# A change to a kernel

A Trainium2 kernel in raw Bass. Each change is traced through the code before it is run; then its result is given, and at the end why.

## The inputs

From the reference program:

~~~python
kernel_name = 'mk_adaln_attn_ffn_d1_seqx_r4_05c4d5'
~~~

The reference program's inputs, by name, type and shape:

~~~text
x: float32 [2, 1024, 256]
cond_1024: float32 [2, 256]
L0_cond_gate_w: float32 [768, 4]
L0_cond_gate_b: float32 [4]
L0_cond_time_w: float32 [256, 8]
L0_cond_time_b: float32 [8]
L0_cond_ew1: float32 [4, 256, 1024]
L0_cond_eb1: float32 [4, 1024]
L0_cond_ew2: float32 [4, 1024, 256]
L0_cond_eb2: float32 [4, 256]
L0_cond_sw1: float32 [256, 1024]
L0_cond_sb1: float32 [1024]
L0_cond_sw2: float32 [1024, 256]
L0_cond_sb2: float32 [256]
L0_attn_w_qkv: float32 [768, 256]
L0_attn_w_proj: float32 [256, 256]
L0_cond2_conv_b: float32 [256]
L0_cond2_Wp: float32 [256, 128]
L0_cond2_bp: float32 [128]
L0_cond2_Ws: float32 [256, 64]
L0_cond2_bs: float32 [64]
L0_cond2_A_log: float32 [64]
L0_cond2_dt_log: float32 [64]
L0_cond2_Wo: float32 [64, 256]
L0_cond2_bo: float32 [256]
L0_ffn_Wr: float32 [256, 8]
L0_ffn_br: float32 [8]
L0_ffn_W1: float32 [8, 256, 1024]
L0_ffn_W2: float32 [8, 1024, 256]
~~~

## The kernel

This version passes the check below. Parts that the changes do not touch are left out, as marked.

~~~python
from contextlib import ExitStack
import concourse.bass as bass
from concourse import mybir
F32 = mybir.dt.float32
F32R = mybir.dt.float32r
BF16 = mybir.dt.bfloat16
I32 = mybir.dt.int32
ALU = mybir.AluOpType
ACT = mybir.ActivationFunctionType
AX = mybir.AxisListType.X
P = 128
NB, L, C = 2, 1024, 256
CK = C // P
T = NB * L
LT = L // P
TT = T // P
FF = 1024
FC = FF // P
NE, TOPK = 4, 2
STEPS = NB * (1 + TOPK)
QUADS = STEPS * FC // 4
QB = QUADS // NB
H, D = 16, 16
HG = 4
GROUPS = NB * H // HG
# ... lines 26 to 32 stand in the diff
REGION = [(0, L3), (L3, 2 * L3), (2 * L3, L)]
CUTS = [[(max(a, 512 * t) - 512 * t, min(z, 512 * t + 512) - 512 * t, r)
         for r, (a, z) in enumerate(REGION) if max(a, 512 * t) < min(z, 512 * t + 512)] for t in range(2)]
Q_PART = (0, 0, 1)
K_PART = (0, 1, 0)
TERMS = len(Q_PART)
LANE = 64
STACKED = TERMS * D
LOADS = 2 * TERMS
UNITS = HG * LT
QK_AT = [(1, 15), (1, 23), (2, 15), (2, 23)]
VALUES_AFTER = [5, 6] + [2 * v + 4 for v in range(2, LT + LT)]
FIRST_VALUES_AFTER = [7, 8, 9, 10] + [2 * v + 4 for v in range(4, LT + LT)]
TURN_AFTER = [3, 4]
EARLY = 7
RMS_EPS = 1.1920928955078125e-07
NORM_EPS = 1e-12
def layer_kernel(nc, a, out):
    with ExitStack() as ctx:
        def sem(name):
            return ctx.enter_context(nc.semaphore(name))
        base = -(-nc.sbuf_base // 64) * 64
        ARENA = 204 * 1024
        ctx.enter_context(nc.sbuf_tensor("arena", [P, ARENA // 4], F32))
        cursor = [base]
        def sb(name, shape, dt, at=None):
            size = 1
            for s in shape[1:]:
                size *= s
            size *= 2 if dt == BF16 else 4
            if at is None:
                at = cursor
            off = at[0]
            at[0] = off + -(-size // 32) * 32
            assert at[0] <= base + ARENA, (name, at[0] - base - ARENA)
            return nc.alloc_sbuf_tensor_at(name, shape, dt, offset=off)
# ... lines 69 to 80 left out
        eb2_col = sb("eb2_col", [P, CK, NE], F32)
        sb2_col = sb("sb2_col", [P, CK], F32)
        b1_col = sb("b1_col", [P, STEPS * FC], F32)
        convb_col = sb("convb_col", [P, CK], F32)
        bp_b = sb("bp_b", [P, 1], F32)
        bp_c = sb("bp_c", [P, 1], F32)
        bs_col = sb("bs_col", [P, 1], F32)
        wp_sb = sb("wp_sb", [P, CK, 2 * N], F32)
        ws_sb = sb("ws_sb", [P, CK, N], F32)
        wo_sb = sb("wo_sb", [P, C], F32)
        bo_col = sb("bo_col", [P, CK], F32)
        bo_at = cursor[0]
        bo_wide = sb("bo_wide", [P, CK, P], F32)
        bo_high = sb("bo_high", [2, C], F32R, [bo_at])
        bo_part = sb("bo_part", [2, C], F32, [bo_at])
        bo_row = sb("bo_row", [2, C], F32)
        bo_split = sb("bo_split", [2, C], F32R)
        ones_r = sb("ones_r", [2, P], F32R)
        wowr = sb("wowr", [P, NB, RE], F32)
        blr_row = sb("blr_row", [P, RE], F32)
        wr_sb = sb("wr_sb", [P, CK, RE], F32)
# ... lines 102 to 107 stand in the diff
        iota_start = sb("iota_start", [P, TW + 1], F32)
        iota_lane = sb("iota_lane", [P, P], F32)
        iota_tile = sb("iota_tile", [P, TILES], F32)
        pick_row = sb("pick_row", [NB, NB, P], F32)
        piece_sum = sb("piece_sum", [P, CK, NB, 4], F32)
        region_w = sb("region_w", [P, 5, CK, NE], F32)
        sil = sb("sil", [P, 3, CK, NB], F32)
        gs = sb("gs", [NB, 12, 8], F32)
        gsc = sb("gsc", [NB, 12], F32)
        picked = sb("picked", [P, NB, 8], F32)
        scale_col = sb("scale_col", [P, QUADS, 3], F32)
        eb2w = sb("eb2w", [P, CK, NB, NE], F32)
        bias_col = sb("bias_col", [P, CK, NB, 3], F32)
        expert_i = sb("expert_i", [1, NB, TOPK], I32)
        decay = sb("decay", [P, 7], F32)
        route = sb("route", [P, TT, RE], F32)
        prob = sb("prob", [P, TT], F32)
        v_inv2 = sb("v_inv2", [P, TT, H], F32)
        token_s = sb("token_s", [P, TILES], I32)
        act_warm = sb("act_warm", [1, 1], F32)
        prob_s = sb("prob_s", [P, TILES], F32)
        tile_i = sb("tile_i", [P, TILES], I32)
        stage = cursor[0]
        at = [stage]
# ... lines 132 to 155 left out
        at = [x_at[0]]
        parts = [sb(f"parts_{i}", [P, 2, L], F32R, at) for i in range(2)]
        assert at[0] <= x_at[1]
        at = [y_at]
# ... lines 160 to 166 left out
        at = [after_x]
# ... lines 168 to 175 left out
        at = [wq_at]
        y_r = sb("y_r", [P, LT, HG], F32, at)
        y_d = sb("y_d", [P, LT, HG], F32, at)
        ctx_tm = sb("ctx_tm", [P, TT, C], F32, at)
        ctxT = [sb(f"ctxT_{i}", [P, 2, CK, P], F32, at) for i in range(2)]
        after_b = at[0]
        WE = 16384
        top = base + ARENA - RE * WE
        w_all = sb("w_all", [P, RE, CK * FF + FC * C], F32, [top])
        spare = (base + ARENA - after_b) // WE
        at = [stage]
        x2T = sb("x2T", [P, CK, T], F32, at)
        convT = sb("convT", [P, CK, T], F32, at)
        woT = sb("woT", [P, CK, P], F32, [at[0]])
        lane_hot = sb("lane_hot", [P, TT, P], F32R, at)
        tile_hot = sb("tile_hot", [P, TT, 3, TW], F32R, at)
        under_route = -(-(at[0] - top) // WE)
        x3_tm = sb("x3_tm", [P, TT, C], F32, [stage + 16384])
        at = [split_at + 16384]
        gate_b = sb("gate_b", [P, L], F32, at)
        gate_e = sb("gate_e", [P, L], F32, at)
        gate_c = sb("gate_c", [P, L], F32, at)
# ... lines 198 to 205 stand in the diff
        sl = sb("sl", [P, TT], F32, at)
        past = sb("past", [P, TT, TW + 1], F32, at)
        in_tile = sb("in_tile", [P, TT, TW], F32, at)
        tile_of = sb("tile_of", [P, TT], F32, at)
# ... lines 210 to 217 stand in the diff
        x2s = [sb(f"x2s_{i}", [P, C], F32, at) for i in range(2)]
        xsT_hi = [sb(f"xsT_hi{i}", [P, CK, P], F32R, at) for i in range(2)]
        xsT_lo = [sb(f"xsT_lo{i}", [P, CK, P], F32R, at) for i in range(2)]
        fh = [sb(f"fh_{i}", [P, FF], F32, at) for i in range(2)]
        w1b_at = at[0] - 4 * FF
        fhT_hi = sb("fhT_hi", [P, FC, P], F32R, at)
        fhT_lo = sb("fhT_lo", [P, FC, P], F32R, at)
        fo = [sb(f"fo_{i}", [P, C], F32, at) for i in range(2)]
        assert at[0] <= top
        at = [w1b_at]
        w1b_hi = sb("w1b_hi", [P, 2, CK * 512], F32R, at)
        w1b_lo = sb("w1b_lo", [P, 2, CK * 512], F32R, at)
        assert at[0] <= top
        psum = ctx.enter_context(nc.psum_tensor("psum", [P, 8, 512], F32))
        def bank(i):
            return psum[:, i, :]
        def setup_bank(m):
            return bank((4, 5, 6, 7, 3, 0, 1, 2, 2, 3, 0, 1)[m])
        def qkv_bank(i):
# ... lines 237 to 244 stand in the diff
        x3_d = nc.dram_tensor("x3_d", [T, C], F32).ap()
        x2_d = nc.dram_tensor("x2_d", [T, C], F32).ap()
        x3_rows = x3_d.rearrange("(b n i p) c -> n p b i c", b=NB, n=2, p=P)
        out_rows = out.rearrange("b l c -> (b l) c")
        x_first = sem("x_first")
        x_in = [sem(f"x_in{b}") for b in range(NB)]
        const_in = sem("const_in")
        wproj_in = sem("wproj_in")
        b1_in = sem("b1_in")
        bias_in = sem("bias_in")
        late_in = sem("late_in")
        consts_made = sem("consts_made")
        ones_made = sem("ones_made")
        pool_step = sem("pool_step")
        setup_filled = sem("setup_filled")
        hi_out = sem("hi_out")
        lo_out = sem("lo_out")
        gate_read = sem("gate_read")
        gate_logits = sem("gate_logits")
        gate_exp = sem("gate_exp")
# ... lines 265 to 320 left out
        neg_abs = sem("neg_abs")
        soft_log = sem("soft_log")
        soft_exp = sem("soft_exp")
        tanh_done = sem("tanh_done")
        state_out = sem("state_out")
        wo_turned = sem("wo_turned")
        wo_out = sem("wo_out")
        wowr_made = sem("wowr_made")
        wowr_out = sem("wowr_out")
        wowr_base = sem("wowr_base")
        bo_ready = sem("bo_ready")
        bo_spread = sem("bo_spread")
        x3_made = sem("x3_made")
        x3_out = sem("x3_out")
        logits_made = sem("logits_made")
        logits_out = sem("logits_out")
        route_done = sem("route_done")
        onehot_done = sem("onehot_done")
        ranks_made = sem("ranks_made")
        rstep = sem("rstep")
# ... lines 341 to 346 stand in the diff
        xs_in = [sem(f"xs_in{i}") for i in range(2)]
        xs_turned = sem("xs_turned")
        x_hi_out = sem("x_hi_out")
        x_lo_out = sem("x_lo_out")
        w1_hi = sem("w1_hi")
        w1_split = sem("w1_split")
        w1_used = sem("w1_used")
        w2_hi = sem("w2_hi")
        w2_split = sem("w2_split")
        w2_used = sem("w2_used")
        fh_out = sem("fh_out")
        fh_turned = sem("fh_turned")
        fhT_hi_out = sem("fhT_hi_out")
        fhT_lo_out = sem("fhT_lo_out")
        fo_out = sem("fo_out")
        x2_stored = sem("x2_stored")
        rows_base = sem("rows_base")
        x2s_in = [sem(f"x2s_in{i}") for i in range(2)]
        out_stored = [sem(f"out_stored{i}") for i in range(2)]
        def wide(ap, axis, n):
            v = ap.unsqueeze(axis)
            shape = list(v.shape)
            shape[axis] = n
            return v.to_broadcast(shape)
        def after(eng, s, value):
            if not isinstance(value, int) or value > 0:
# ... lines 373 to 396 left out
        def steps(eng, step):
            for s in range(RE - 2):
                step(s, s % 2, s // 2)
            with eng.Fori((RE - 2) // 2, (TILES - 3) // 2) as m:
                step(2 * m, 0, m)
                step(2 * m + 1, 1, m)
            for s in range(TILES - 3, TILES - 1):
                step(s, s % 2, s // 2)
        def is_tile(s):
            return not isinstance(s, int) or 0 <= s < TILES
# ... lines 407 to 420 left out
        def _(sp):
            def load_x(i0, i1, done):
                sp.dma_start(x_tm[:, i0:i1, :], a["x"].rearrange("b (i p) c -> p (b i) c", p=P)[:, i0:i1, :])\
                    .then_inc(done, 16)
            chosen = {}
            def load_pair(s, i, k):
                n = 4 * s + 2 * i + k
                after(sp, w_split, 2 * n - 2)
# ... lines 429 to 435 left out
                sp.dma_start(raw1[k][:], w1.rearrange("(k p) f -> p k f", p=P)[:, :, bass.ds(f0, 2 * P)])\
                    .then_inc(raw_in[k], 16)
                sp.dma_start(raw2[k][:], w2.rearrange("(f p) c -> p f c", p=P)[:, bass.ds(f0 // P, 2), :])\
                    .then_inc(raw_in[k], 16)
            def store_parts(b, k):
                u = 4 * b + k
                sp.wait_ge(part_lo, 2 * u + 2 if b == 0 else 8 + k + 1)
                sp.dma_start(parts_d[b, k].rearrange("s p n -> p s n"), parts[u % 2][:].bitcast(F32))\
# ... lines 444 to 449 left out
            sp.dma_start(qkv_raw[:], a["w_qkv"].rearrange("(r p) c -> p r c", p=P)).then_inc(wproj_in, 16)
            sp.dma_start(proj_raw[:], a["w_proj"].rearrange("(r p) c -> p r c", p=P)).then_inc(wproj_in, 16)
            for k in range(2):
                load_pair(0, 1, k)
            for dst, src in ((eb2_col[:, 0, :], a["eb2"][:, 0:P].rearrange("e p -> p e")),
                             (eb2_col[:, 1, :], a["eb2"][:, P:C].rearrange("e p -> p e")),
                             (sb2_col[:], col(a["sb2"]))):
                sp.dma_start(dst, src, allow_slow_non_contiguous=True).then_inc(bias_in, 16)
            sp.wait_ge(wowr_base, 1)
            for dst, src in late_consts:
                sp.dma_start(dst, src, allow_slow_non_contiguous=True).then_inc(late_in, 16)
            def choose(s):
                if s % 3:
                    b, k = s // 3, s % 3 - 1
                    chosen[s] = sp.value_load(expert_i[0:1, b, k:k + 1], min_val=0, max_val=NE - 1)
            def load_b1(s):
                src = a["eb1"][bass.ds(chosen[s], 1), :].rearrange("e f -> (e f)") if s % 3 else a["sb1"]
                sp.dma_start(b1_col[:, s * FC:(s + 1) * FC], col(src),
                             allow_slow_non_contiguous=True).then_inc(b1_in, 16)
            sp.wait_ge(experts_known, 1)
# ... lines 470 to 485 left out
            def load_stacks(g):
# ... lines 487 to 489 left out
                if g == 0:
                    sp.wait_ge(turned, 8)
                elif g >= 2:
                    sp.wait_ge(scored, HG * LT * (g - 1))
                for kk, (stack, order) in enumerate(((q_stack, Q_PART), (k_stack, K_PART))):
                    if g < 2 or hg % 2 == 0:
                        u = 4 * b + cq + 2 * kk
                        sp.wait_ge(parts_out[u % 2], 16 * (u // 2 + 1))
                    for t, s in enumerate(order):
                        src = parts_d[b, cq + 2 * kk, s, r, :].rearrange("(j l d) n -> l d j n", l=2, d=D)
                        for lane in range(2):
                            row = LANE * lane + D * t
                            sp.dma_start(stack[g % 2][row:row + D, :, :].bitcast(F32), src[lane])\
                                .then_inc(stack_in[g % 2], 16)
            def load_expert(e):
                at_e = w_all[:, RE - 1 - e, :]
                sp.dma_start(at_e[:, 0:CK * FF].rearrange("p (k f) -> p k f", k=CK),
                             a["W1"][e].rearrange("(k p) f -> p k f", p=P)).then_inc(expert_in[e], 16)
                sp.dma_start(at_e[:, CK * FF:].rearrange("p (f c) -> p f c", f=FC),
                             a["W2"][e].rearrange("(f p) c -> p f c", p=P)).then_inc(expert_in[e], 16)
            load_stacks(0)
            sp.wait_ge(unit_done, 2 * FC * STEPS)
            for g in range(1, GROUPS):
                load_stacks(g)
                if 2 <= g <= 3:
                    for k in range(2):
                        store_parts(1, 2 * g - 4 + k)
                if g == 3:
                    for e in range(spare):
                        load_expert(e)
            for b in range(NB):
                sp.wait_ge(x2_done, (b + 1) * LT // 2)
                sp.dma_start(x2_d[b * L:(b + 1) * L, :].rearrange("(i p) c -> p i c", p=P),
                             x_tm[:, b * LT:(b + 1) * LT, :]).then_inc(x2_stored, 16)
            sp.wait_ge(proj_made, TT // 2)
            sp.wait_ge(ctxT_out, TT // 2)
            for e in range(spare, RE - under_route):
                if e == 4:
                    sp.wait_ge(x3_stored, 16 * 2 * NB)
                load_expert(e)
            sp.wait_ge(tokens_known, 1)
            for i in range(2):
                sp.wait_ge(xs_in[i], 16)
            sp.wait_ge(x2s_in[0], 16)
            for e in range(RE - under_route, RE):
                load_expert(e)
            sp.wait_ge(x2_stored, 16 * NB)
            for i in range(2):
                sp.wait_ge(out_stored[i], 16 * ((TILES + 1 - i) // 2))
        @block.gpsimd
        def _(pool):
            steps = [0]
            def link(ins):
                steps[0] += 1
                ins.then_inc(pool_step, 1)
# ... lines 545 to 556 stand in the diff
            pool.iota(iota_e[:], pattern=[[1, RE]], base=0, channel_multiplier=0,
                      allow_small_or_imprecise_dtypes=True)
            pool.iota(iota_tok[:], pattern=[[P, TT]], base=0, channel_multiplier=0,
                      allow_small_or_imprecise_dtypes=True)
            pool.iota(iota_start[:], pattern=[[P, TW + 1]], base=0, channel_multiplier=0,
# ... lines 562 to 568 stand in the diff
            def split_quad(q):
                for k in range(4):
                    u = 4 * q + k
                    pair, j = k // 2, k % 2
                    if j == 0:
                        pool.wait_ge(raw_in[pair], 32 * (q + 1))
                    after(pool, unit_done, 2 * u - 6)
                    pool.sem_inc(pool_passed, 1)
                    r1, r2 = raw1[pair][:, :, j * P:(j + 1) * P], raw2[pair][:, j, :]
                    pool.tensor_copy(w1h[k][:], r1)
                    pool.tensor_copy(w2h[k][:], r2).then_inc(w_part, 1)
                    pool.wait_ge(w_part, u + 1)
                    pool.tensor_tensor(w1l[k][:], r1, w1h[k][:].bitcast(F32), ALU.subtract).then_inc(w1_ready, 1)
                    pool.tensor_tensor(w2l[k][:], r2, w2h[k][:].bitcast(F32), ALU.subtract)\
                        .then_inc(w_split, 1)
            split_quad(0)
            with pool.Fori(1, QUADS) as q:
                split_quad(q)
            pool.wait_ge(unit_done, 2 * FC * STEPS)
            for i in range(2):
                pool.memset(v_ones[i][:, :, :, D:VW], 0.0).then_inc(v_base, 1)
# ... lines 590 to 610 left out
            pool.tensor_copy(ones_r[:], ones[0:2, :])
# ... lines 612 to 616 left out
            pool.tensor_tensor(bo_split[:], bo_row[:], bo_part[:], ALU.subtract).then_inc(bo_ready, 1)
            pool.wait_ge(bo_ready, 3)
            pool.tensor_copy(bo_wide[:], wide(bo_col[:], 2, P)).then_inc(bo_spread, 1)
# ... lines 620 to 624 left out
            pool.wait_ge(tokens_known, 1)
            pool.wait_ge(x2_stored, 16 * NB)
            pool.wait_ge(x3_stored, 16 * 2 * NB)
            def gather(dst, src, s, done):
                pool.indirect_dma_start(out=dst, out_offset=None, in_=src[:, :],
                                        in_offset=bass.IndirectOffsetOnAxis(ap=token_s[:, s:s + 1], axis=0),
                                        bounds_check=T - 1, oob_is_err=False).then_inc(done, 16)
# ... lines 632 to 641 left out
            for s in range(TILES):
                if s + 1 < TILES:
                    load_x2(s + 1)
                if s + 3 < TILES:
                    load_x3(s + 3)
                pool.wait_ge(fo_out, s + 1)
                pool.indirect_dma_start(out=out_rows,
                                        out_offset=bass.IndirectOffsetOnAxis(ap=token_s[:, s:s + 1], axis=0),
                                        in_=fo[s % 2][:], in_offset=None,
                                        bounds_check=T - 1, oob_is_err=False).then_inc(out_stored[s % 2], 16)
        @block.scalar
        def _(act):
            act.dma_start(b1_col[:, 0:FC], col(a["sb1"]), allow_slow_non_contiguous=True).then_inc(b1_in, 16)
            for dst, src in ((cond_col[:, 0, :], a["cond"][:, 0:P].rearrange("b p -> p b")),
# ... lines 656 to 660 left out
                act.dma_start(dst, src, allow_slow_non_contiguous=True).then_inc(const_in, 16)
            def hi_parts(m):
                act.wait_ge(setup_filled, m + 1)
                src = setup_bank(m)
                if m < 8:
                    b, c, t = m // 4, m % 2, m // 2 % 2
                    for n, (x0, x1, r) in enumerate(CUTS[t]):
                        ins = act.activation(x_hi[b][:, c, 512 * t + x0:512 * t + x1], src[:, x0:x1], ACT.Copy,
# ... lines 669 to 671 left out
                if m < 10:
                    dst = wq_h[:, m - 8, 0:512]
                else:
                    src = src.rearrange("p (k r) -> p k r", k=CK)
                    dst = wq_h[:, :, 512:768] if m == 10 else projT[:]
                act.copy(dst, src).then_inc(hi_out, 1)
# ... lines 678 to 706 left out
            def exp_unit(g, u):
# ... lines 708 to 712 left out
                act.activation(pexp[mt % 2][:, 2 * j:2 * j + 2, 512 * h:512 * h + 512],
                               psum[:, 2 * r:2 * r + 2, :], ACT.Exp, scale=D ** -0.5)\
# ... lines 715 to 829 left out
            def gelu_tile(s, i):
                act.wait_ge(w1_used, 2 * s + 2)
                after(act, fh_turned, s - 1)
                act.activation(fh[i][:].rearrange("p (h n) -> p h n", h=2),
                               psum[:, 2 * i:2 * i + 2, :], ACT.Gelu).then_inc(fh_out, 1)
            def w1_hi_parts(s, e):
                if isinstance(s, int) and s < RE:
                    act.wait_ge(expert_in[s], 32)
                for h in range(2):
                    if not isinstance(s, int) or s > 2:
# ... lines 840 to 842 left out
                    act.copy(split_quarter(w1b_hi if isinstance(s, int) and s == 1 else w_hi, h), quarter(e, h))\
# ... lines 844 to 871 left out
            act.activation(act_warm[:], ones[0:1, 0:1], ACT.Gelu)
# ... lines 873 to 881 left out
        def _(dve):
            def chain(s):
                n = [0]
                def link(ins):
                    n[0] += 1
                    ins.then_inc(s, 1)
                    dve.wait_ge(s, n[0])
                return link
            def stt(out, in0, scalar, in1, op0, op1):
                return dve.scalar_tensor_tensor(out=out, in0=in0, scalar=scalar, in1=in1, op0=op0, op1=op1)
            def lo_part(m):
                dve.wait_ge(hi_out, m + 1)
                src = setup_bank(m)
                if m < 8:
                    c = slice(512 * (m // 2 % 2), 512 * (m // 2 % 2) + 512)
                    dst, hi = x_lo[m // 4][:, m % 2, c], x_hi[m // 4][:, m % 2, c]
                elif m < 10:
                    dst, hi = wq_l[:, m - 8, 0:512], wq_h[:, m - 8, 0:512]
                else:
                    src = src.rearrange("p (k r) -> p k r", k=CK)
                    dst, hi = wq_l[:, :, 512:768], wq_h[:, :, 512:768]
                dve.tensor_tensor(dst, src, hi.bitcast(F32), ALU.subtract).then_inc(lo_out, 1)
# ... lines 904 to 913 left out
            def region_weights():
                dve.wait_ge(const_in, 16 * CONSTS)
                link(dve.tensor_scalar(region_w[:, 3], by_group[:, 0], 1.0 / L, None, ALU.mult))
                link(stt(region_w[:, 0], by_group[:, 1], 1.0 / (L - L3), region_w[:, 3], ALU.mult, ALU.add))
                link(stt(region_w[:, 1], by_group[:, 2], 1.0 / (L - L3), region_w[:, 3], ALU.mult, ALU.add))
                stt(region_w[:, 2], by_group[:, 2], 1.0 / (L - L3), region_w[:, 0], ALU.mult, ALU.add)\
# ... lines 920 to 927 left out
            def gate_shift():
# ... lines 929 to 933 left out
                dve.tensor_scalar(gs[:, 5, 0:NE], gs[:, 0, 0:NE], gsc[:, 0:1], None, ALU.subtract)\
# ... lines 935 to 940 left out
            def gate_top(k):
                left = gs[:, 7 if k == 0 else 10, 0:NE]
                link(dve.tensor_reduce(gsc[:, 3 + k:4 + k], left, AX, ALU.max))
                link(dve.tensor_scalar(gs[:, 11, 0:NE], left, gsc[:, 3 + k:4 + k], None, ALU.is_equal))
                link(stt(gs[:, 11, 0:NE], gs[:, 11, 0:NE], -8.0, iota_e[0:NB, 0:NE], ALU.mult, ALU.add))
                link(dve.tensor_reduce(gsc[:, 5 + k:6 + k], gs[:, 11, 0:NE], AX, ALU.min))
                link(dve.tensor_scalar(gs[:, 8 + k, 0:NE], gs[:, 11, 0:NE], gsc[:, 5 + k:6 + k], None,
                                       ALU.is_equal))
                if k == 0:
                    link(stt(gs[:, 10, 0:NE], gs[:, 8, 0:NE], -2.0, left, ALU.mult, ALU.add))
            def gate_row():
# ... lines 952 to 956 left out
                stt(gs[:, 5, 4:8], gs[:, 9, 0:NE], gs[:, 5, 1:2], gs[:, 10, 0:NE], ALU.mult, ALU.add)\
# ... lines 958 to 963 left out
            def gate_scales():
                for q in range(2):
                    for r, left_out in ((0, 2.0), (1, 1.0)):
                        stt(by_pass[:, :, 1:3, q, r], picked[:, :, 2:4], left_out, picked[:, :, 0:2],
                            ALU.not_equal, ALU.mult)
                    dve.tensor_copy(by_pass[:, :, 1:3, q, 2], picked[:, :, 0:2])
            def gate_biases():
                dve.wait_ge(bias_in, 16 * 3)
                link(dve.tensor_tensor(eb2w[:], wide(eb2_col[:], 2, NB), wide(picked[:, :, 4:8], 1, CK), ALU.mult))
# ... lines 973 to 978 left out
                for b in range(NB):
                    ins = dve.tensor_tensor(bias_col[:, :, b, :], bias_col[:, :, b, :], wide(sb2_col[:], 2, 3),
# ... lines 981 to 1010 left out
            def split_quad(q, between=None, turns_from=None, setup=None, units=range(8)):
                for k in units:
# ... lines 1013 to 1023 left out
                    for x0, x1, r in cuts:
                        ins = stt(hl[k % 4][:, x0:x1], hid[k % 4][:, x0:x1], w[r],
                                  hh[k % 4][:, x0:x1].bitcast(F32), ALU.mult, ALU.subtract)
# ... lines 1027 to 1031 left out
            def y_out(b):
                for n in range(4):
# ... lines 1034 to 1036 left out
                    for x0, x1, r in CUTS[t]:
                        ins = stt(y_lo[:, c, 512 * t + x0:512 * t + x1], y[:, x0:x1],
                                  bias_col[:, c, b, r:r + 1],
                                  y_hi[:, c, 512 * t + x0:512 * t + x1].bitcast(F32), ALU.add, ALU.subtract)
# ... lines 1041 to 1065 left out
            def inverse_root():
# ... lines 1067 to 1069 left out
                nlink(dve.tensor_scalar(r[:].bitcast(I32), r[:].bitcast(I32), -1.0, float(0x5f3759df),
# ... lines 1071 to 1076 left out
            def norm(b, n):
# ... lines 1078 to 1082 left out
                dve.tensor_tensor(qk, qk, wide(scale, 3, D), ALU.mult)\
                    .then_inc(normed, 1)
            def second_part(w):
                dve.wait_ge(part_hi, w + 1)
                c = slice(512 * (w % 2), 512 * (w % 2) + 512)
                dve.tensor_tensor(parts[w // 2 % 2][:, 1, c], bank(0 if w % 2 else 2),
                                  parts[w // 2 % 2][:, 0, c].bitcast(F32), ALU.subtract).then_inc(part_lo, 1)
# ... lines 1090 to 1106 left out
            def split_parts(k):
                r = pair(("qk", k, 0))
                src = psum[:, 2 * r:2 * r + 2, :]
# ... lines 1110 to 1112 left out
                plink(dve.tensor_copy(hi, src))
                dve.tensor_tensor(lo, src, hi.bitcast(F32), ALU.subtract).then_inc(part_lo, 1)
# ... lines 1115 to 1119 left out
            def finish_group(b, hg):
                g = (H // HG) * b + hg
                after(dve, ctx_done, g)
                for h in range(2):
# ... lines 1124 to 1128 left out
                    dve.tensor_tensor(y_tm[:, i4], y[:, :, :, 0:D], wide(y_r[:, i4, :], 3, D), ALU.mult)\
# ... lines 1130 to 1140 left out
                dve.tensor_tensor(y_dot[:], v, wide(y_d[:], 3, D), ALU.mult).then_inc(post_step, 1)
                dve.wait_ge(post_step, 6 * g + 6)
                dve.tensor_tensor(ctx_tm[:, bass.ds(b * LT, LT), bass.ds(hg * HG * D, HG * D)].rearrange(
                    "p i (j d) -> p i j d", d=D), y_tm[:], y_dot[:], ALU.subtract).then_inc(ctx_done, 1)
# ... lines 1145 to 1163 left out
            def past_tap(b):
                dve.wait_ge(x2T_out, 4 * b + 4)
                for c in range(CK):
                    s = slice(b * L + 1, (b + 1) * L)
                    ins = stt(convT[:, c, s], x2T[:, c, b * L:(b + 1) * L - 1], cond_col[:, c, 0:1],
# ... lines 1169 to 1186 left out
            for n in range(2):
                c = slice(512 * n, 512 * n + 512)
                dve.wait_ge(seq_made, n + 3)
                link(dve.tensor_scalar(gate_b[:, c], bank(n), bp_b[:, 0:1], None, ALU.add))
                stt(gate_e[:, c], gate_b[:, c], -1.0, gate_b[:, c], ALU.mult, ALU.min).then_inc(neg_abs, 1)
            dve.wait_ge(decay_e, 2)
            link(stt(decay[:, 4:6], decay[:, 0:2], 0.0, decay[:, 2:4], ALU.max, ALU.add))
            link(dve.tensor_tensor(decay[:, 6:7], decay[:, 4:5], decay[:, 5:6], ALU.mult))
            link(dve.tensor_scalar(decay[:, 6:7], decay[:, 6:7], -1.0, 1.0, ALU.mult, ALU.add))
            for n in range(2):
                c = slice(512 * n, 512 * n + 512)
                dve.wait_ge(soft_log, n + 1)
                link(stt(gate_b[:, c], gate_b[:, c], 0.0, gate_e[:, c], ALU.max, ALU.add))
                link(stt(gate_b[:, c], gate_b[:, c], decay[:, 5:6], seq_u[:, c], ALU.mult, ALU.mult))
                link(dve.tensor_tensor_scan(gate_e[:, c], decay[:, 6:7].to_broadcast([P, 512]), gate_b[:, c],
                                            gate_e[:, 511:512] if n else 0.0, ALU.mult, ALU.add))
                dve.wait_ge(tanh_done, n + 1)
                dve.tensor_tensor(seq_u[:, c], gate_e[:, c], gate_c[:, c], ALU.mult).then_inc(state_out, 1)
            link = chain(rstep)
            dve.wait_ge(logits_made, 1)
            dve.tensor_tensor(route[:], bank(7)[:, 0:TT * RE].rearrange("p (i e) -> p i e", e=RE),
                              wide(blr_row[:], 1, TT), ALU.add).then_inc(logits_out, 1)
            dve.wait_ge(route_done, 1)
            link(dve.tensor_reduce(prob[:], route[:], AX, ALU.max))
# ... lines 1211 to 1262 stand in the diff
                if is_tile(s + 2):
                    x_lo_part(s + 2, i)
                    w1_lo_parts(s + 2, e2)
                o_tile(s, i, m)
                w2_lo_part(s + 1, e1, 0)
                h_lo_parts(s + 1)
                w2_lo_part(s + 1, e1, 1)
            def w1_lo_parts(s, e):
                for h in range(2):
                    dve.wait_ge(w1_hi, 2 * s + 1 + h)
                    lo, hi = (w1b_lo, w1b_hi) if isinstance(s, int) and s == 1 else (w_lo, w_hi)
                    dve.tensor_tensor(split_quarter(lo, h), quarter(e, h),
                                      split_quarter(hi, h).bitcast(F32), ALU.subtract).then_inc(w1_split, 1)
            def w2_lo_part(s, e, q):
                dve.wait_ge(w2_hi, 2 * s + 1 + q)
                dve.tensor_tensor(split_quarter(w_lo, 2 + q), quarter(e, 2 + q),
                                  split_quarter(w_hi, 2 + q).bitcast(F32), ALU.subtract).then_inc(w2_split, 1)
            def h_lo_parts(s):
                for h in range(2):
                    dve.wait_ge(fhT_hi_out, 2 * s + 1 + h)
                    f = slice(4 * h, 4 * h + 4)
                    dve.tensor_tensor(fhT_lo[:, f, :].rearrange("p f n -> p (f n)"), bank(4 + h),
                                      fhT_hi[:, f, :].rearrange("p f n -> p (f n)").bitcast(F32),
                                      ALU.subtract).then_inc(fhT_lo_out, 1)
            def x_lo_part(s, i):
                dve.wait_ge(x_hi_out, s + 1)
                dve.tensor_tensor(xsT_lo[i][:].rearrange("p k n -> p (k n)"), bank(6)[:, 0:C],
                                  xsT_hi[i][:].rearrange("p k n -> p (k n)").bitcast(F32), ALU.subtract)\
                    .then_inc(x_lo_out, 1)
            def o_tile(s, i, m):
# ... lines 1293 to 1295 left out
                stt(fo[i][:], bank(7)[:, 0:C], prob_s[:, bass.ds(s, 1)], x2s[i][:], ALU.mult, ALU.add)\
# ... lines 1297 to 1306 left out
            o_tile(TILES - 1, 0, TILES // 2)
        @block.tensor
        def _(pe):
            pe.wait_ge(ones_made, 1)
            for n in range(4):
                pe.matmul(bank(7), ones[:], wide(ones[:], 1, 4), start=(n == 0), stop=(n == 3))
            pe.wait_ge(consts_made, 1)
            def fill(m):
                for n in range(4):
                    if m < 8:
                        c, i = m % 2, 4 * (m // 2) + n
                        src = x_tm[:, i, c * P:(c + 1) * P]
                    elif m < 10:
                        src = qkv_raw[:, n, (m - 8) * P:(m - 7) * P]
                    else:
                        c, r = n // 2, n % 2
                        src = (qkv_raw[:, 4 + r, :] if m == 10 else proj_raw[:, r, :])[:, c * P:(c + 1) * P]
                    ins = pe.transpose(setup_bank(m)[:, n * P:(n + 1) * P], src, ident[:])
# ... lines 1325 to 1344 left out
            def setup0(k):
# ... lines 1346 to 1351 left out
                if k < 4:
                    if k == 0:
                        pe.wait_ge(x_in[1], 16)
                    fill(4 + k)
# ... lines 1356 to 1359 left out
            def setup1(k):
# ... lines 1361 to 1368 left out
                elif 3 <= k <= 6:
                    if k == 3:
                        pe.wait_ge(wproj_in, 32)
                    fill(5 + k)
            for m in range(4):
# ... lines 1374 to 1377 left out
                fill(m)
# ... lines 1379 to 1430 left out
            def turn(g, h):
                pe.wait_ge(yT_out, 2 * g + h + 1)
                for i in range(LT // 2):
                    ins = pe.transpose(psum[:, 6 + h, i * P:(i + 1) * P],
                                       yT[:, 512 * h + i * P:512 * h + (i + 1) * P], ident[:])
                ins.then_inc(y_turned, 1)
            def turn_b(k, r):
                pe.wait_ge(normed, 8)
                for i in range(LT):
                    ins = pe.transpose(psum[:, 2 * r + i // 4, (i % 4) * P:(i % 4 + 1) * P],
# ... lines 1441 to 1453 left out
            def scores(g, u, r):
                i, mt, h, j = g % 2, u // HG, u % HG // 2, u % 2
                for lane in range(2):
                    rows = slice(LANE * lane, LANE * lane + STACKED)
                    ins = pe.matmul(psum[:, 2 * r + lane, :], k_stack[i][rows, j, mt * P:(mt + 1) * P],
                                    q_stack[i][rows, j, 512 * h:512 * h + 512], start=True, stop=True)
                ins.then_inc(scored, 1)
            def values(g, v):
# ... lines 1462 to 1467 left out
                for j in range(HG):
                    ins = pe.matmul(psum[VW * j:VW * j + VW, 6 + h, :], v_ones[i][:, mt, j, :],
# ... lines 1470 to 1598 left out
            for k, w, src in ((1, ws_sb[:], x2T), (0, wp_sb[:, :, 0:N], convT), (2, wp_sb[:, :, N:2 * N], convT)):
# ... lines 1600 to 1602 left out
                for n in range(2):
                    for c in range(CK):
                        for b in range(NB):
                            s = slice(b * L + 512 * n, b * L + 512 * n + 512)
                            ins = pe.matmul(psum[half[b], 2 * k + n, :], w[:, c, :], src[:, c, s],
# ... lines 1608 to 1610 left out
            bo_twice = wide(bo_split[:], 1, 2)
# ... lines 1612 to 1615 left out
            def make_x3(u):
                for n in range(2):
                    for b in range(NB):
                        i = 2 * u + n
                        ins = pe.matmul(bank(x3_bank(2 * u + b))[:, n * C:(n + 1) * C],
                                        seq_u[half[b], i * P:(i + 1) * P], wo_sb[half[b], :],
                                        start=False, stop=(n == 1))
                ins.then_inc(x3_made, 1)
            pe.wait_ge(bo_ready, 3)
            pe.wait_ge(neg_abs, 2)
            for u in range(3):
                if u == 2:
                    pe.wait_ge(tanh_done, 2)
                bias_x3(u)
            logits = bank(7)[:, 0:TT * RE].rearrange("p (b i e) -> p i b e", b=NB, e=RE)
            for n in range(2):
                pe.wait_ge(state_out, n + 1)
                for i in range(4 * n, 4 * n + 4):
                    ins = pe.matmul(logits[:, i], seq_u[:, i * P:(i + 1) * P], wowr[:], start=True, stop=True)
            ins.then_inc(logits_made, 1)
            make_x3(0)
# ... lines 1637 to 1645 stand in the diff
            bias_x3(3)
            make_x3(3)
            keep_warm(8)
            pe.wait_ge(x3_out, TT // 2)
# ... lines 1650 to 1658 stand in the diff
                for c in range(CK):
                    ins = pe.transpose(bank(6)[:, c * P:(c + 1) * P], xs[i][:, c * P:(c + 1) * P], ident[:])
                ins.then_inc(xs_turned, 1)
            def half_up(s, i, h):
                pe.wait_ge(w1_split, 2 * s + h + 1)
                hi, lo = (w1b_hi, w1b_lo) if isinstance(s, int) and s == 1 else (w_hi, w_lo)
                for c in range(CK):
                    w = slice(512 * c, 512 * c + 512)
                    ins = three(psum[:, 2 * i + h, :], (xsT_hi[i][:, c, :], xsT_lo[i][:, c, :]),
                                (hi[:, h, w], lo[:, h, w]), c == 0, c == CK - 1)
                ins.then_inc(w1_used, 1)
            def expert_up(s, i):
                pe.wait_ge(x_lo_out, s + 1)
                after(pe, fh_out, s - 1)
                for h in range(2):
# ... lines 1674 to 1679 stand in the diff
                                       fh[i][:, f * P:(f + 1) * P], ident[:])
                ins.then_inc(fh_turned, 1)
            def expert_down(s, i):
                after(pe, fo_out, s)
                for q in range(2):
                    pe.wait_ge(fhT_lo_out, 2 * s + q + 1)
                    pe.wait_ge(w2_split, 2 * s + q + 1)
                    for f in range(4 * q, 4 * q + 4):
                        w = slice((f % 4) * C, (f % 4 + 1) * C)
                        ins = three(bank(7)[:, 0:C], (fhT_hi[:, f, :], fhT_lo[:, f, :]),
                                    (w_hi[:, 2 + q, w], w_lo[:, 2 + q, w]), f == 0, f == FC - 1)
                    ins.then_inc(w2_used, 1)
            def tile(s, i, n, up=True, turn=True):
                turn_h(s, i)
                if up:
                    expert_up(s + 1, 1 - i)
                if turn:
                    turn_x(s + 2, i, n)
                expert_down(s, i)
            keep_warm(5)
            turn_x(0, 0, 1)
# ... lines 1701 to 1708 left out
            with pe.Fori(0, (TILES - 3) // 2) as m:
                tile(2 * m + 1, 1, m + 2)
                tile(2 * m + 2, 0, m + 3)
            tile(TILES - 2, 1, 0, turn=False)
            tile(TILES - 1, 0, 0, up=False, turn=False)
# ... lines 1714 to 1735 left out
~~~

## The check

Each version is built for the chip and then run in the instruction-level simulator with its race detector on. The run must end, and the outputs must be finite and agree with the reference within bounds. A version can fail by a data race, a semaphore race, a deadlock, NaN or inf, wrong values, a read of memory that it has not written, or a refusal by the build. The simulator fills memory that was never written with NaN and refuses most reads of bytes that still belong to an earlier tile.

## Change 1, to the kernel above

~~~diff
--- before.py
+++ after.py
@@ -26,7 +26,6 @@
 VW = 32
 N = 64
 RE = 8
-NO_TOKEN = 2.0 * T
 TILES = (T - RE) // P + RE
 TW = TILES + TILES % 2
 L3 = L // 3
@@ -102,6 +101,7 @@
         br_row = sb("br_row", [P, RE], F32)
         tri = sb("tri", [P, P], F32)
         ones = sb("ones", [P, P], F32)
+        scan_keep = sb("scan_keep", [P, RE, TT], F32)
         iota_e = sb("iota_e", [P, RE], F32)
         iota_tok = sb("iota_tok", [P, TT], F32)
         token1 = sb("token1", [P, TT], F32)
@@ -198,8 +198,10 @@
         seq_u = sb("seq_u", [P, L], F32, at)
         at = [split_at + 16384]
         rt = [sb(f"rt_{i}", [P, TT, RE], F32, at) for i in range(9)]
-        onehot = rt[2]
+        onehot = sb("onehot", [P, RE, TT], F32, at)
+        onehot_of = onehot[:].rearrange("p e i -> p i e")
         rk = [sb(f"rk_{i}", [P, RE, TT], F32, at) for i in range(2)]
+        seen = sb("seen", [P, RE, TT], F32, at)
         re = [sb(f"re_{i}", [P, RE], F32, at) for i in range(4)]
         tl = sb("tl", [P, TILES, RE], F32, at)
         tf = sb("tf", [P, TILES], F32, at)
@@ -210,8 +212,6 @@
         lane = sb("lane", [P, TT], F32, at)
         prob_hi = sb("prob_hi", [P, TT], F32R, at)
         prob_lo = sb("prob_lo", [P, TT], F32, at)
-        no_token = sb("no_token", [P, TILES], F32, at)
-        token_f = sb("token_f", [P, TILES], F32, at)
         assert at[0] <= split_at + 16384 + 3 * 4 * L
         at = [stage]
         xs = [sb(f"xs_{i}", [P, C], F32, at) for i in range(2)]
@@ -237,8 +237,8 @@
             return 2 + 2 * (i % 2)
         def x2_bank(w):
             return bank((2, 3, 6, 7)[w % 4])
-        rank_within = psum[:, 7, TT * RE:2 * TT * RE]
-        rank_total = psum[:, 7, 2 * TT * RE:3 * TT * RE]
+        rank_all = psum[:, 7, TT * RE:2 * TT * RE]
+        count_all = psum[:, 7, 2 * TT * RE:2 * TT * RE + RE]
         def x3_bank(w):
             return (0, 1, 2, 3, 4, 5, 0, 1)[w]
         parts_d = nc.dram_tensor("parts_d", [NB, 4, 2, P, L], F32).ap()
@@ -341,6 +341,9 @@
         slots_done = sem("slots_done")
         lanes_made = sem("lanes_made")
         tokens_made = sem("tokens_made")
+        probs_hot = sem("probs_hot")
+        probs_made = sem("probs_made")
+        probs_known = sem("probs_known")
         tokens_known = sem("tokens_known")
         x3_stored = sem("x3_stored")
         expert_in = [sem(f"expert_in{e}") for e in range(RE)]
@@ -545,12 +548,14 @@
                 pool.wait_ge(pool_step, steps[0])
             pool.memset(ones[:], 1.0).then_inc(ones_made, 1)
             pool.memset(ident[:], 0.0)
-            pool.memset(tri[:], 1.0)
+            pool.memset(tri[:], 0.0)
+            pool.memset(scan_keep[:], 1.0)
             pool.memset(wowr[:], 0.0).then_inc(wowr_base, 1)
             link(pool.memset(pick_row[:], 0.0))
             pool.affine_select(out=ident[:], in_=ident[:], compare_op=ALU.not_equal, fill=1.0, base=0,
                                pattern=[[-1, P]], channel_multiplier=1)
-            pool.affine_select(out=tri[:], in_=tri[:], compare_op=ALU.is_gt, fill=0.0, base=0,
+            pool.memset(scan_keep[:, :, 0:1], 0.0)
+            pool.affine_select(out=tri[:], in_=tri[:], compare_op=ALU.is_gt, fill=-1.0, base=0,
                                pattern=[[1, P]], channel_multiplier=-1)
             pool.affine_select(out=pick_row[:], in_=pick_row[:], compare_op=ALU.not_equal, fill=1.0, base=0,
                                pattern=[[-1, NB], [0, P]], channel_multiplier=1)
@@ -562,7 +567,7 @@
                       allow_small_or_imprecise_dtypes=True)
             pool.iota(iota_lane[:], pattern=[[1, P]], base=0, channel_multiplier=0,
                       allow_small_or_imprecise_dtypes=True)
-            pool.iota(token1[:], pattern=[[P, TT]], base=1, channel_multiplier=1,
+            pool.iota(token1[:], pattern=[[P, TT]], base=-T, channel_multiplier=1,
                       allow_small_or_imprecise_dtypes=True)
             pool.iota(iota_tile[:], pattern=[[1, TILES]], base=0, channel_multiplier=0,
                       allow_small_or_imprecise_dtypes=True).then_inc(consts_made, 1)
@@ -1211,52 +1216,43 @@
             link(dve.tensor_tensor(rt[0][:], route[:], wide(prob[:], 2, RE), ALU.is_equal))
             link(stt(rt[1][:], rt[0][:], -float(RE), wide(iota_e[:], 1, TT), ALU.mult, ALU.add))
             link(dve.tensor_reduce(sl[:], rt[1][:], AX, ALU.min))
-            stt(onehot[:], wide(iota_e[:], 1, TT), -float(RE), wide(sl[:], 2, RE), ALU.add, ALU.is_equal)\
+            link(stt(onehot_of, wide(iota_e[:], 1, TT), -float(RE), wide(sl[:], 2, RE), ALU.add, ALU.is_equal))
+            dve.tensor_tensor_scan(seen[:].rearrange("p e i -> p (e i)"), scan_keep[:].rearrange("p e i -> p (e i)"),
+                                   onehot[:].rearrange("p e i -> p (e i)"), 0.0, ALU.mult, ALU.add)\
                 .then_inc(onehot_done, 1)
             link(dve.tensor_copy(prob_hi[:], prob[:]))
             link(dve.tensor_tensor(prob_lo[:], prob[:], prob_hi[:].bitcast(F32), ALU.subtract))
             dve.wait_ge(ranks_made, 1)
-            within = rank_within.rearrange("p (i e) -> p i e", e=RE)
-            link(dve.tensor_copy(rt[3][:].rearrange("p i e -> p (i e)"), rank_total))
-            total, k, step = rt[3], 3, 1
-            while step < TT:
-                src, dst = rt[k], rt[k + 1]
-                dve.tensor_copy(dst[:, 0:step, :], src[:, 0:step, :])
-                link(dve.tensor_tensor(dst[:, step:, :], src[:, step:, :], src[:, 0:TT - step, :], ALU.add))
-                k, step = k + 1, 2 * step
-            running = rt[k]
-            link(dve.tensor_tensor(rt[0][:], running[:], total[:], ALU.subtract))
-            link(dve.tensor_tensor(rt[1][:], within, rt[0][:], ALU.add))
-            link(dve.tensor_tensor(rk[0][:], wide(running[:, TT - 1, :], 2, TT), wide(iota_tok[:], 1, RE),
+            link(dve.tensor_tensor(rk[0][:], wide(count_all, 2, TT), wide(iota_tok[:], 1, RE),
                                    ALU.is_gt))
             link(dve.tensor_reduce(re[0][:], rk[0][:], AX, ALU.add))
             link(dve.tensor_scalar(re[1][:], re[0][:], 1.0, None, ALU.max))
             link(dve.tensor_tensor_scan(re[2][:], ones[:, 0:RE], re[1][:], 0.0, ALU.mult, ALU.add))
             link(dve.tensor_tensor(re[3][:], re[2][:], re[1][:], ALU.subtract))
-            link(stt(rt[8][:], wide(re[3][:], 1, TT), float(P), rt[1][:], ALU.mult, ALU.add))
-            link(dve.tensor_tensor(rt[0][:], rt[8][:], onehot[:], ALU.mult))
+            link(stt(rt[8][:], wide(re[3][:], 1, TT), float(P), rank_all.rearrange("p (e i) -> p i e", e=RE),
+                     ALU.mult, ALU.add))
+            link(dve.tensor_tensor(rt[0][:], rt[8][:], onehot_of, ALU.mult))
             link(dve.tensor_reduce(sl[:], rt[0][:], AX, ALU.add))
             link(dve.tensor_tensor(past[:], wide(sl[:], 2, TW + 1), wide(iota_start[:], 1, TT), ALU.is_ge))
             dve.tensor_reduce(tile_of[:], past[:, :, 1:TW], AX, ALU.add)
             link(dve.tensor_tensor(in_tile[:], past[:, :, 0:TW], past[:, :, 1:], ALU.subtract))
             link(stt(lane[:], tile_of[:], -float(P), sl[:], ALU.mult, ALU.add))
             dve.tensor_tensor(tile_hot[:, :, 0, :], in_tile[:], wide(token1[:], 2, TW), ALU.mult)
-            dve.tensor_tensor(tile_hot[:, :, 1, :], in_tile[:], wide(prob_hi[:].bitcast(F32), 2, TW), ALU.mult)
-            dve.tensor_tensor(tile_hot[:, :, 2, :], in_tile[:], wide(prob_lo[:], 2, TW), ALU.mult)
             for n in range(2):
                 i8 = slice(8 * n, 8 * n + 8)
                 dve.tensor_tensor(lane_hot[:, i8, :], wide(lane[:, i8], 2, P), wide(iota_lane[:], 1, 8),
                                   ALU.is_equal).then_inc(lanes_made, 1)
+            dve.tensor_tensor(tile_hot[:, :, 1, :], in_tile[:], wide(prob_hi[:].bitcast(F32), 2, TW), ALU.mult)
+            dve.tensor_tensor(tile_hot[:, :, 2, :], in_tile[:], wide(prob_lo[:], 2, TW), ALU.mult).then_inc(probs_hot, 1)
             link(dve.tensor_tensor(tl[:], wide(iota_tile[:], 2, RE), wide(re[2][:], 1, TILES), ALU.is_ge))
             link(dve.tensor_reduce(tf[:], tl[:], AX, ALU.add))
             link(dve.tensor_scalar(tf[:], tf[:], float(RE - 1), None, ALU.min))
             dve.tensor_scalar(tile_i[:], tf[:], -1.0, float(RE - 1), ALU.mult, ALU.add).then_inc(slots_done, 1)
             dve.wait_ge(tokens_made, 1)
-            link(dve.tensor_scalar(no_token[:], bank(2)[:, 0:TILES], 0.0, NO_TOKEN, ALU.is_equal, ALU.mult))
-            link(stt(token_f[:], bank(2)[:, 0:TILES], -1.0, no_token[:], ALU.add, ALU.add))
-            dve.tensor_copy(token_s[:], token_f[:]).then_inc(tokens_known, 1)
-            link(dve.tensor_copy(prob_s[:], bank(2)[:, 2 * TW:2 * TW + TILES]))
-            link(dve.tensor_tensor(prob_s[:], bank(2)[:, TW:TW + TILES], prob_s[:], ALU.add))
+            dve.tensor_scalar(token_s[:], bank(2)[:, 0:TILES], float(T), None, ALU.add).then_inc(tokens_known, 1)
+            dve.wait_ge(probs_made, 1)
+            link(dve.tensor_copy(prob_s[:], bank(5)[:, TW:TW + TILES]))
+            dve.tensor_tensor(prob_s[:], bank(5)[:, 0:TILES], prob_s[:], ALU.add).then_inc(probs_known, 1)
             def dve_step(s, i, m):
                 e1 = place_of_expert(dve, s + 1)
                 e2 = place_of_expert(dve, s + 2)
@@ -1637,9 +1633,10 @@
             make_x3(1)
             def rank():
                 pe.wait_ge(onehot_done, 1)
-                flat = onehot[:].rearrange("p i e -> p (i e)")
-                pe.matmul(rank_within, tri[:], flat, start=True, stop=True)
-                pe.matmul(rank_total, ones[:], flat, start=True, stop=True).then_inc(ranks_made, 1)
+                pe.matmul(count_all, ones[:], seen[:, :, TT - 1], start=True, stop=True)
+                pe.matmul(rank_all, tri[:], onehot[:].rearrange("p e i -> p (e i)"), start=True, stop=False)
+                pe.matmul(rank_all, ones[:], seen[:].rearrange("p e i -> p (e i)"), start=False, stop=True)\
+                    .then_inc(ranks_made, 1)
             rank()
             make_x3(2)
             pe.wait_ge(x3_out, 2)
@@ -1650,9 +1647,14 @@
             for i in range(TT):
                 if i % 8 == 0:
                     pe.wait_ge(lanes_made, i // 8 + 1)
-                ins = pe.matmul(bank(2)[:, 0:3 * TW], lane_hot[:, i, :],
-                                tile_hot[:, i].rearrange("p a s -> p (a s)"), start=(i == 0), stop=(i == TT - 1))
+                ins = pe.matmul(bank(2)[:, 0:TW], lane_hot[:, i, :], tile_hot[:, i, 0, :],
+                                start=(i == 0), stop=(i == TT - 1))
             ins.then_inc(tokens_made, 1)
+            pe.wait_ge(probs_hot, 1)
+            for i in range(TT):
+                ins = pe.matmul(bank(5)[:, 0:2 * TW], lane_hot[:, i, :],
+                                tile_hot[:, i, 1:3].rearrange("p a s -> p (a s)"), start=(i == 0), stop=(i == TT - 1))
+            ins.then_inc(probs_made, 1)
             def turn_x(s, i, n):
                 pe.wait_ge(xs_in[i], 16 * n)
                 after(pe, x_lo_out, s)
@@ -1674,6 +1676,8 @@
                     half_up(s, i, h)
             def turn_h(s, i):
                 pe.wait_ge(fh_out, s + 1)
+                if isinstance(s, int) and s == 0:
+                    pe.wait_ge(probs_known, 1)
                 after(pe, fhT_lo_out, 2 * s)
                 for f in range(FC):
                     ins = pe.transpose(psum[:, 4 + f // 4, (f % 4) * P:(f % 4 + 1) * P],
~~~

### Trace

1. Hunks in order.
 - `NO_TOKEN` goes.
 - `scan_keep` [P,8,16] F32 (512 B) enters the persistent area.
 - `onehot` becomes its own [P,RE,TT] tile with view `onehot_of`; `seen` is new; `no_token` and `token_f` go.
 - Bank 7: `rank_all` takes columns 128:256, `count_all` 256:264.
 - New semaphores: `probs_hot`, `probs_made`, `probs_known`.
 - Pool: `tri` becomes 0/-1, `scan_keep` gets ones with zeros at column 0, `token1` has base -T.
 - DVE: a scan replaces the doubling loop; the prob parts of `tile_hot` move after `lane_hot`; token and prob evacuation is split over banks 2 and 5.
 - PE: three rank matmuls, a token group in bank 2 (24 columns), a prob group in bank 5 (48 columns), and a wait in `turn_h` for s == 0.

2. Space in the route overlay, limit 3*4*1024 = 12288 B. TILES = 2040//128 + 8 = 23, TW = 24. rt 4608, onehot 512, rk 1024, seen 512, re 128, tl 736, tf 96, sl 64, past 1600, in_tile 1536, tile_of 64, lane 64, prob_hi 64, prob_lo 64. The sum is 11072, so the assert holds. The overlay lies over `gate_b`, `gate_e` and `gate_c`. Their last readers are the DVE scans and multiplies up to `state_out`, and DVE reaches the route only through `logits_made`, which follows both `state_out` counts. That closes.

3. Rank arithmetic. `tri` keeps 0 where i-p > 0 and takes -1 where i <= p. The scan computes keep*state + onehot with keep 0 at i = 0 of each expert, so `seen[p,e,i]` is the inclusive count over tiles 0..i. For output row m: ones·seen gives all tokens of e in tiles <= i; tri·onehot subtracts those of tile i with p >= m. What remains is the exclusive rank: tile 0, m = 0 gives 0, and a middle tile i = 7 gives tiles 0..6 plus rows below m. `count_all` uses `seen[:, :, 15]`, the total. Values are right.

4. Bank 7 flags. `count_all` has start and stop; `rank_all` then starts again in the same bank. By the Trainium skill's PSUM page a start clears bits, not data, so the finished count survives. The second rank matmul has start=False onto columns whose bits the first has just set, so it adds. `ranks_made` sits on the last matmul, and DVE waits for it. Each DVE instruction takes one PSUM tensor input. Closed.

5. Is `scan_keep` complete before the scan? Both memsets precede the last Pool iota carrying `consts_made`. Between the ones and the zeros stands `link(pool.memset(pick_row...))` with its wait, and every core writes its own partitions. PE waits on `consts_made` before the setup fills and DVE works from their results. `onehot` is linked before the scan reads it. Closed.

6. Tokens. `token1` = 128i + p - 2048, from -2048 to -1, never 0. An assigned slot gives token-2048, plus 2048 gives the token. An empty slot gives 2048, above `bounds_check=T - 1` = 2047, so it stays out of bounds as 4095 was. Magnitude is at most 2048, as before, so the F32R product keeps the same width.

7. Tile_hot part 0 is written before `lane_hot` and is covered by `lanes_made`, in the in-order DVE queue. Parts 1 and 2 are disjoint bytes from what the token group reads; `probs_hot` is on the later of them. PE waits for `probs_hot` before the second group. No cycle: DVE emits `probs_hot` before it waits on `tokens_made`.

8. Bank 5. `x3_bank(5)` is bank 5, and PE has passed `pe.wait_ge(x3_out, TT // 2)`. The next printed writer is `turn_h`, banks 4 and 5, which for s = 0 waits on `probs_known`, set by the last DVE read. Could `keep_warm` write bank 5? `keep_warm(8)` runs before the x3_out wait, when bank 5 may still hold x3 data, so a target of bank 5 would already be unsafe; its lines are left out.

9. `prob_s` is no longer linked after its last write. Its reader is `o_tile(0)`. DVE's `h_lo_parts(0)` must precede it and waits on `fhT_hi_out`, downstream of `fh_turned`, downstream of `turn_h(0)` and `probs_known`. The read is ordered.

10. Lifetime of `lane_hot` and `tile_hot`. They lie at stage+32768..stage+45568 (x2T 16384, convT 16384, 8192, 4608). `w_all` begins at `top` = base + 208896 - 131072 = base + 77824, and `under_route` counts the expert slots reaching under that end. It is at least 1 when stage-base exceeds 32256. `w_hi` and `w_lo` are 16384 B each and appear in none of the printed stage overlays, though they must lie below `top`; split_at + 16384 + 12288 + 4096 (`seq_u`) also closes at exactly 32768 B. So a 32 KiB split area before stage is strongly indicated, and with several KiB of constants `under_route` is then 1. Its declaration is left out.

11. Who protects those bytes? SP runs `sp.wait_ge(tokens_known, 1)`, then `xs_in[i]` 16 for both, `x2s_in[0]` 16, then `load_expert(e)` for `range(RE - under_route, RE)`: e = 7 writes `w_all[:, 0]`, from `top` up. Before the change `tokens_known` followed `tokens_made`, the last read of `lane_hot` and `tile_hot`. After it, `tokens_made` covers only part 0. The 16 prob matmuls still read `lane_hot[:, i, :]` and `tile_hot[:, i, 1:3]`, and they complete at `probs_made`. SP waits on neither `probs_made` nor `probs_known`; the only wait on `probs_known` is PE's.

12. Can the gather waits supply the order? `xs_in` at 16 is the first gather into each buffer, which needs only `tokens_known` and the stores. `x2s_in[0]` at 16 is the first x2 gather. It would follow the prob matmuls only if Pool issued it behind a third x3 gather that waits for `xs_turned`, since `turn_x(0)` is later in PE order. That prologue (lines 632 to 641) is left out. A first x2 gather issued before the blocking third x3 gather leaves the expert DMA and the PE reads unordered.

13. Weighing. Rank, token, bank and count changes close. The open fault is the expert-7 DMA over the one-hot tiles, guarded by a semaphore that now fires before their last readers. It rests on two left-out places, the stage offset and the Pool prologue. A detector that demands an order would report it even if the matmuls usually finish sooner. A data race is the forecast.

Verdict before the run: it fails with a data race (chance of passing: 39 in 100).

### Result

The version failed with a data race.

~~~text
RaceCondition: Single-core race (core 0)
WRITE(w_all_176) without proper synchronization with prior op READ(tile_hot_181) which is PE instruction #2770, but this WRITE is only synchronized with PE instructions through #2754. The current op is SDMA packets on HWDGE queue of SP (qSPDynamicHW) engines 0,1,2,3,4,5,6,7,8,9,10,11,12,13,14,15 (#198 on engine 0).
Prior Instruction I-8301 :  PE Matmult out=[dt.float32@psum_set+2560:[[4096, 128], [1, 48]]] in=[dt.float32r@tile_hot_181_set+1104:[[1152, 128], [1, 48]], dt.float32r@lane_hot_180_set+1920:[[2048, 128], [1, 128]]] start_tensor_calc=False stop_tensor_calc=True tile_size=(128, 128) tile_position=(0, 0)  update:S[probs_made]++1
Current Instruction I-653 :  SP DMACopy wait:S[x2s_in0]>=16 out=[dt.float32@w_all_176_set+4096:[[32768, 128], [1024, 2], [1, 1024]]] in=[dt.float32@in_L0_ffn_W1_set+1572864:[[1024, 128], [131072, 2], [1, 1024]]] queue=qSPDynamicHW mode=Copy oob_is_err=True cce_op=AluOpType.bypass single_packet=False ant_dge_precooked=True  update:S[expert_in6]+=16
~~~

## Trying a fix

Step 11 found it. `tokens_made` covers PE through #2754; #2770 is the sixteenth prob matmul (`tile_hot` offset 1104), signalling `probs_made`. The writer is SP's `expert_in6` load at `w_all` row 1, so `under_route` is 2. SP's final loads need `probs_made`.

~~~diff
--- before.py
+++ after.py
@@ -532,4 +532,5 @@
                 load_expert(e)
             sp.wait_ge(tokens_known, 1)
+            sp.wait_ge(probs_made, 1)
             for i in range(2):
                 sp.wait_ge(xs_in[i], 16)
~~~

`probs_made` fires on the last matmul that reads either one-hot tile, so both remaining expert loads come after all of those reads. PE reaches it through `lanes_made` and `probs_hot`, which need none of the delayed loads, so no cycle appears. No space or count changes. The printed gather buffers end below `stage + 32768`, where `lane_hot` begins. A residual risk is a second fault in left-out code, such as the bank that `keep_warm` writes. Chance of passing: 88 in 100.

The patched version passed the check.

The run confirms that the added wait removes the race; it was made in the simulator, and the patched version was not run on a chip. The patch cures the fault: `probs_made` comes from the last matmul that reads either one-hot tile. It gives up only the overlap of the last two expert loads with the prob matmuls, and keeps the split evacuation. The forecast's worry about `keep_warm` was a guess at left-out lines.

## Why change 1 failed

The deciding rule comes from the code and the message: a DMA may rewrite an overlaid buffer that another engine reads only after a wait that follows the buffer's last reader. Before the change `tokens_known` followed every matmul that read the one-hot tiles, so it protected them from the last expert loads.

On a chip nothing orders this DMA with the matmuls, since engines synchronise only through semaphores (the Trainium skill's overview pages). Corrupted gate probabilities are possible there, depending on timing; not run.

The trace in hindsight. The forecast was right, and step 11 decided it: SP waits on neither `probs_made` nor `probs_known`.

Step 10 is false in "`under_route` is then 1"; the first load after the waits is expert 6, so it is 2. An `under_route` of 2 needs stage - base above 77824 - 45568 + 16384 = 48640, so at least 15872 B beyond a 32 KiB split area lie before `stage`.

Step 11 names only "e = 7" for `range(RE - under_route, RE)`, which holds 6 and 7. Step 13 repeats it in "expert-7 DMA"; the reported write is expert 6.

Steps 10 and 12 rested on left-out lines. The result settles both doubts: the regions overlap, and `x2s_in[0]` does not order the prob matmuls.

To carry over. When a change splits one group of reads and lets the old completion signal fire after the first part, look up every wait on that signal and on the signals raised behind it (here `tokens_known` behind `tokens_made`), including a DMA queue's wait that guards reuse of the same bytes, and check that it still follows the last reader.
